# Interleaved start-up with three staging buffers, a rebuilt bank-history function, and a reordered final pair of tiles

A Trainium2 kernel in raw Bass, reviewed for correctness before it was run.

## The reference

~~~python
import numpy as np
import jax
import jax.numpy as jnp
def _softmax(x, axis=-1):
    return jax.nn.softmax(x, axis=axis)
def _gelu(x):
    return jax.nn.gelu(x, approximate=True)
def _silu(x):
    return jax.nn.silu(x)
def _sigmoid(x):
    return jax.nn.sigmoid(x)
def _layernorm(x, axis=-1, eps=1e-05):
    m = jnp.mean(x, axis=axis, keepdims=True)
    v = jnp.var(x, axis=axis, keepdims=True)
    return (x - m) / jnp.sqrt(v + eps)
def _scatter_add(tgt, idx, src, axis=0):
    return tgt.at[idx].add(src)
def _segment_sum(src, seg, n):
    return jax.ops.segment_sum(src, seg, n)
kernel_name = 'mk_dlrm_tower_d1_rec_r8_aaba21'
def setup_inputs(seed: int=0):
    np.random.seed(seed)
    _w = jnp.asarray
    def _rec_inputs():
        import jax
        import jax.numpy as jnp
        _tk = jax.random.key(seed)
        ids = jnp.stack([jax.random.randint(jax.random.fold_in(_tk, 200 + f), (2048,), 0, v, jnp.int32) for f, v in enumerate([125000, 1000, 1250, 1250, 12500, 1250, 12500, 1000, 12500, 12500, 1000, 12500, 1250, 12500, 12500, 12500, 1250, 1000, 1250, 1250, 1000, 1250, 1000, 1250, 1250, 1250])], axis=1)
        tbl_0 = 0.05 * jax.random.normal(jax.random.fold_in(_tk, 500 + 0), (125000, 128), jnp.float32)
        tbl_1 = 0.05 * jax.random.normal(jax.random.fold_in(_tk, 500 + 1), (1000, 128), jnp.float32)
        tbl_2 = 0.05 * jax.random.normal(jax.random.fold_in(_tk, 500 + 2), (1250, 128), jnp.float32)
        tbl_3 = 0.05 * jax.random.normal(jax.random.fold_in(_tk, 500 + 3), (1250, 128), jnp.float32)
        tbl_4 = 0.05 * jax.random.normal(jax.random.fold_in(_tk, 500 + 4), (12500, 128), jnp.float32)
        tbl_5 = 0.05 * jax.random.normal(jax.random.fold_in(_tk, 500 + 5), (1250, 128), jnp.float32)
        tbl_6 = 0.05 * jax.random.normal(jax.random.fold_in(_tk, 500 + 6), (12500, 128), jnp.float32)
        tbl_7 = 0.05 * jax.random.normal(jax.random.fold_in(_tk, 500 + 7), (1000, 128), jnp.float32)
        tbl_8 = 0.05 * jax.random.normal(jax.random.fold_in(_tk, 500 + 8), (12500, 128), jnp.float32)
        tbl_9 = 0.05 * jax.random.normal(jax.random.fold_in(_tk, 500 + 9), (12500, 128), jnp.float32)
        tbl_10 = 0.05 * jax.random.normal(jax.random.fold_in(_tk, 500 + 10), (1000, 128), jnp.float32)
        tbl_11 = 0.05 * jax.random.normal(jax.random.fold_in(_tk, 500 + 11), (12500, 128), jnp.float32)
        tbl_12 = 0.05 * jax.random.normal(jax.random.fold_in(_tk, 500 + 12), (1250, 128), jnp.float32)
        tbl_13 = 0.05 * jax.random.normal(jax.random.fold_in(_tk, 500 + 13), (12500, 128), jnp.float32)
        tbl_14 = 0.05 * jax.random.normal(jax.random.fold_in(_tk, 500 + 14), (12500, 128), jnp.float32)
        tbl_15 = 0.05 * jax.random.normal(jax.random.fold_in(_tk, 500 + 15), (12500, 128), jnp.float32)
        tbl_16 = 0.05 * jax.random.normal(jax.random.fold_in(_tk, 500 + 16), (1250, 128), jnp.float32)
        tbl_17 = 0.05 * jax.random.normal(jax.random.fold_in(_tk, 500 + 17), (1000, 128), jnp.float32)
        tbl_18 = 0.05 * jax.random.normal(jax.random.fold_in(_tk, 500 + 18), (1250, 128), jnp.float32)
        tbl_19 = 0.05 * jax.random.normal(jax.random.fold_in(_tk, 500 + 19), (1250, 128), jnp.float32)
        tbl_20 = 0.05 * jax.random.normal(jax.random.fold_in(_tk, 500 + 20), (1000, 128), jnp.float32)
        tbl_21 = 0.05 * jax.random.normal(jax.random.fold_in(_tk, 500 + 21), (1250, 128), jnp.float32)
        tbl_22 = 0.05 * jax.random.normal(jax.random.fold_in(_tk, 500 + 22), (1000, 128), jnp.float32)
        tbl_23 = 0.05 * jax.random.normal(jax.random.fold_in(_tk, 500 + 23), (1250, 128), jnp.float32)
        tbl_24 = 0.05 * jax.random.normal(jax.random.fold_in(_tk, 500 + 24), (1250, 128), jnp.float32)
        tbl_25 = 0.05 * jax.random.normal(jax.random.fold_in(_tk, 500 + 25), (1250, 128), jnp.float32)
        _rk = jax.random.fold_in(_tk, 7)
        r_dense_features = -0.000520686 + 1.00062 * jax.random.normal(jax.random.fold_in(_rk, 101), (2048, 128), jnp.float32)
        W_top1 = 0.0405887 * jax.random.normal(jax.random.fold_in(_tk, 801), (607, 512), jnp.float32)
        W_top2 = 0.0441942 * jax.random.normal(jax.random.fold_in(_tk, 802), (512, 256), jnp.float32)
        W_top3 = 0.0625 * jax.random.normal(jax.random.fold_in(_tk, 803), (256, 1), jnp.float32)
        b_top1 = jnp.zeros((512,), jnp.float32)
        b_top2 = jnp.zeros((256,), jnp.float32)
        return (r_dense_features, ids, tbl_0, tbl_1, tbl_2, tbl_3, tbl_4, tbl_5, tbl_6, tbl_7, tbl_8, tbl_9, tbl_10, tbl_11, tbl_12, tbl_13, tbl_14, tbl_15, tbl_16, tbl_17, tbl_18, tbl_19, tbl_20, tbl_21, tbl_22, tbl_23, tbl_24, tbl_25, W_top1, b_top1, W_top2, b_top2, W_top3)
    r_dense_features, ids, tbl_0, tbl_1, tbl_2, tbl_3, tbl_4, tbl_5, tbl_6, tbl_7, tbl_8, tbl_9, tbl_10, tbl_11, tbl_12, tbl_13, tbl_14, tbl_15, tbl_16, tbl_17, tbl_18, tbl_19, tbl_20, tbl_21, tbl_22, tbl_23, tbl_24, tbl_25, W_top1, b_top1, W_top2, b_top2, W_top3 = _rec_inputs()
    def _L0_rec_setup():
        import jax, jax.numpy as jnp
        import numpy as np
        B, F, D = (2048, 26, 128)
        key = jax.random.key(seed)
        k1, k2 = jax.random.split(key)
        dense_features = jax.random.normal(k1, (B, D), dtype=jnp.float32)
        sparse_values = jax.random.normal(k2, (B, F, D), dtype=jnp.float32)
        return {'dense_features': dense_features, 'sparse_values': sparse_values}
    _L0_rec_all = _L0_rec_setup()
    _L0_rec_in = {k: v for k, v in _L0_rec_all.items() if k in ()}
    del _L0_rec_all
    return {'r_dense_features': r_dense_features, 'ids': ids, 'tbl_0': tbl_0, 'tbl_1': tbl_1, 'tbl_2': tbl_2, 'tbl_3': tbl_3, 'tbl_4': tbl_4, 'tbl_5': tbl_5, 'tbl_6': tbl_6, 'tbl_7': tbl_7, 'tbl_8': tbl_8, 'tbl_9': tbl_9, 'tbl_10': tbl_10, 'tbl_11': tbl_11, 'tbl_12': tbl_12, 'tbl_13': tbl_13, 'tbl_14': tbl_14, 'tbl_15': tbl_15, 'tbl_16': tbl_16, 'tbl_17': tbl_17, 'tbl_18': tbl_18, 'tbl_19': tbl_19, 'tbl_20': tbl_20, 'tbl_21': tbl_21, 'tbl_22': tbl_22, 'tbl_23': tbl_23, 'tbl_24': tbl_24, 'tbl_25': tbl_25, 'W_top1': W_top1, 'b_top1': b_top1, 'W_top2': W_top2, 'b_top2': b_top2, 'W_top3': W_top3}
def reference(r_dense_features, ids, tbl_0, tbl_1, tbl_2, tbl_3, tbl_4, tbl_5, tbl_6, tbl_7, tbl_8, tbl_9, tbl_10, tbl_11, tbl_12, tbl_13, tbl_14, tbl_15, tbl_16, tbl_17, tbl_18, tbl_19, tbl_20, tbl_21, tbl_22, tbl_23, tbl_24, tbl_25, W_top1, b_top1, W_top2, b_top2, W_top3):
    import jax
    import jax.numpy as jnp
    def _L0_rec_ref(dense_features, sparse_values):
        import jax, jax.numpy as jnp
        import numpy as np
        B, F, D = (2048, 26, 128)
        sd = jnp.einsum('bfd,bd->bf', sparse_values, dense_features)
        ss = jnp.einsum('bfd,bgd->bfg', sparse_values, sparse_values)
        iu, ju = jnp.triu_indices(F, k=1)
        pairs = ss[:, iu, ju]
        return jnp.concatenate([dense_features, sd, pairs], axis=1)
    e = jnp.stack([tbl_0[ids[:, 0]], tbl_1[ids[:, 1]], tbl_2[ids[:, 2]], tbl_3[ids[:, 3]], tbl_4[ids[:, 4]], tbl_5[ids[:, 5]], tbl_6[ids[:, 6]], tbl_7[ids[:, 7]], tbl_8[ids[:, 8]], tbl_9[ids[:, 9]], tbl_10[ids[:, 10]], tbl_11[ids[:, 11]], tbl_12[ids[:, 12]], tbl_13[ids[:, 13]], tbl_14[ids[:, 14]], tbl_15[ids[:, 15]], tbl_16[ids[:, 16]], tbl_17[ids[:, 17]], tbl_18[ids[:, 18]], tbl_19[ids[:, 19]], tbl_20[ids[:, 20]], tbl_21[ids[:, 21]], tbl_22[ids[:, 22]], tbl_23[ids[:, 23]], tbl_24[ids[:, 24]], tbl_25[ids[:, 25]]], axis=1)
    z = _L0_rec_ref(r_dense_features, e)
    z = z.reshape(z.shape[0], -1)
    h = jnp.concatenate([z, r_dense_features], axis=1)
    h = jnp.maximum(h @ W_top1 + b_top1, 0.0)
    h = jnp.maximum(h @ W_top2 + b_top2, 0.0)
    y = h @ W_top3
    return y
_drawn_inputs = setup_inputs
def setup_inputs(seed=0):
    import zlib
    import numpy as np
    out = dict(_drawn_inputs(seed))
    spreads = {'b_top1': (0.0, 0.1), 'b_top2': (0.0, 0.1)}
    factors = {}
    for name, (base, spread) in spreads.items():
        noise = np.random.default_rng([zlib.crc32(name.encode()), seed]).standard_normal(out[name].shape)
        drawn = base * np.exp(spread * noise) if base else spread * noise
        out[name] = jnp.asarray(drawn.astype(out[name].dtype))
    for name, factor in factors.items():
        out[name] = (out[name] * factor).astype(out[name].dtype)
    return out
~~~

## The kernel before

This version passed the check below.

~~~python
from contextlib import ExitStack
import numpy as np
import concourse.bass as bass
from concourse import mybir
F32 = mybir.dt.float32
F32R = mybir.dt.float32r
F16 = mybir.dt.float16
I32 = mybir.dt.int32
ALU = mybir.AluOpType
ACT = mybir.ActivationFunctionType
BATCH = 2048
D = 128
NF = 26
VOCAB = [125000, 1000, 1250, 1250, 12500, 1250, 12500, 1000, 12500, 12500, 1000, 12500, 1250,
         12500, 12500, 12500, 1250, 1000, 1250, 1250, 1000, 1250, 1000, 1250, 1250, 1250]
NP = 7
PICKED = sorted(range(NF), key=lambda f: (VOCAB[f], f))[:NP]
KR = 125
CHS = [VOCAB[f] // KR for f in PICKED]
assert all(VOCAB[f] % KR == 0 and VOCAB[f] <= 2048 for f in PICKED)
GATHERED = [f for f in range(NF) if f not in PICKED]
NV = NF + 1
VECTORS = [NF] + GATHERED + PICKED
NR = 1 + len(GATHERED)
SLOT = 32
P = 128
TILES = BATCH // P
PAIRS_OF_TILES = TILES // 2
H1, H2 = 512, 256
M1, M2 = H1 // P, H2 // P
SHIFTS = NV // 2
NPAIR = NV * SHIFTS
KT = 3
ROWS = NV // KT
KP = ROWS * SHIFTS
WIDE = NV + SHIFTS
GROUP = 4
NG = (NR + GROUP - 1) // GROUP
GROUPS = [list(range(g * GROUP, min(g * GROUP + GROUP, NR))) for g in range(NG)]
GATHERS = [sum(s > 0 for s in slots) for slots in GROUPS]
LOOK = [list(range(k, min(k + 2, NP))) for k in range(0, NP, 2)]
LOOKS = len(LOOK)
LOOK_CH = max(sum(CHS[k] for k in ks) for ks in LOOK)
HOTS = 2
assert LOOKS % HOTS == 0
TBANKS = 3
STAGES = [[[("turn", 0), ("turn", 1)],
           [("turn", 2), ("turn", 3)],
           [("turn", 4)]],
          [[("look", 0), ("turn", 0)],
           [("turn", 1), ("turn", 2)],
           [("look", 1), ("turn", 3), ("look", 2), ("look", 3), ("turn", 4)]]]
LAST_STAGES = [[("turn", 0)], [("turn", 1), ("turn", 2)], [("turn", 3)], [("turn", 4)]]
PASSAGE = [(q, kind, g) for q in range(2) for stage in STAGES[q] for kind, g in stage]
BANK = {x: n % TBANKS for n, x in enumerate(PASSAGE)}
SPREAD_AT = {(0, "turn", 3): 0, (1, "turn", 0): 2, (1, "look", 2): 3}
SPREAD_IN_PRODUCTS = 1
GRAM_BANKS = 2
QUADS = 4
PER_QUAD = P // QUADS
PER_BANK = PER_QUAD // GRAM_BANKS
def pair_rows():
    rows = []
    for i in range(NV):
        for t in range(1, SHIFTS + 1):
            a, b = sorted((VECTORS[i], VECTORS[(i + t) % NV]))
            if b == NF:
                rows.append(D + a)
            else:
                rows.append(D + NF + a * NF - a * (a + 1) // 2 + b - a - 1)
    return rows
def build(nc, dense, ids, ids_picked, tables, w1_pairs, w1_dense, b1, w2, b2, w3, out):
    with ExitStack() as ctx:
        def sb(name, shape, dt=F32):
            return ctx.enter_context(nc.sbuf_tensor(name, shape, dt))
        def sem(name):
            return ctx.enter_context(nc.semaphore(name))
        ident = sb("ident", [P, P])
        w1p = sb("w1p", [KP, KT, H1])
        w1d = sb("w1d", [D, 2, H1])
        w1x = sb("w1x", [D, H1])
        w2s = sb("w2s", [P, M1, H2])
        w3s = sb("w3s", [P, M2])
        b1s = sb("b1s", [P, M1])
        b2s = sb("b2s", [P, M2])
        idx = [sb(f"idx{q}", [P, NF], I32) for q in range(2)]
        rows = [sb(f"rows{q}", [P, NR, D]) for q in range(2)]
        emb = [sb(f"emb{q}", [D, P, SLOT]) for q in range(2)]
        xT = [sb(f"xT{q}", [D, P]) for q in range(2)]
        raw = [sb(f"raw{j}", [KR, max(CHS), D]) for j in range(2)]
        high = [sb(f"high{k}", [KR, CHS[k], D], F32R) for k in range(NP)]
        low = [sb(f"low{k}", [KR, CHS[k], D], F32R) for k in range(NP)]
        row_i = {ch: sb(f"row_i{ch}", [KR, ch], I32) for ch in sorted(set(CHS))}
        row_f = {ch: sb(f"row_f{ch}", [KR, ch]) for ch in sorted(set(CHS))}
        ids_int = sb("ids_int", [P, TILES * NP], I32)
        ids_h = sb("ids_h", [P, 2 * NP], F16)
        ident_h = sb("ident_h", [P, P], F16)
        hot = [sb(f"hot{r}", [KR, LOOK_CH, 2 * P], F32R) for r in range(HOTS)]
        side = sb("side", [D, NP, P])
        gram = sb("gram", [P, SLOT, WIDE])
        packed = sb("packed", [P, NPAIR])
        feat = sb("feat", [KP, KT, P])
        h1 = sb("h1", [P, M1, P])
        h2 = sb("h2", [P, M2, P])
        y_sb = sb("y_sb", [1, P])
        psT = [ctx.enter_context(nc.psum_tensor(f"psT{b}", [P, GROUP, P], F32)) for b in range(TBANKS)]
        psG = ctx.enter_context(nc.psum_tensor("psG", [P, GRAM_BANKS, 512], F32))
        psI = ctx.enter_context(nc.psum_tensor("psI", [P, 2, 2 * P], F32))
        psH1 = ctx.enter_context(nc.psum_tensor("psH1", [P, M1, P], F32))
        psF = ctx.enter_context(nc.psum_tensor("psF", [P, 4, P], F32))
        psH2 = psF
        psY = psF[0:1, KT, :]
        consts_loaded = sem("consts_loaded")
        picks_loaded = sem("picks_loaded")
        ident_zeroed = sem("ident_zeroed")
        ident_ready = sem("ident_ready")
        pads_zeroed = sem("pads_zeroed")
        w1x_ready = sem("w1x_ready")
        ids_loaded = [sem(f"ids_loaded{q}") for q in range(2)]
        dense_loaded = [sem(f"dense_loaded{q}") for q in range(2)]
        gathered = [[sem(f"gathered{q}_{g}") for g in range(NG)] for q in range(2)]
        raw_loaded = [sem(f"raw_loaded{j}") for j in range(2)]
        high_ready = sem("high_ready")
        low_ready = sem("low_ready")
        ident_h_ready = sem("ident_h_ready")
        rows_numbered = sem("rows_numbered")
        row_f_ready = sem("row_f_ready")
        ids_h_ready = sem("ids_h_ready")
        ids_spread = sem("ids_spread")
        hot_ready = sem("hot_ready")
        looked_up = sem("looked_up")
        transposed = sem("transposed")
        turn_moved = sem("turn_moved")
        look_moved = sem("look_moved")
        placed = sem("placed")
        gram_done = sem("gram_done")
        gram_turned = sem("gram_turned")
        packed_ready = sem("packed_ready")
        feat_turned = sem("feat_turned")
        feat_ready = sem("feat_ready")
        l1_done = sem("l1_done")
        h1_ready = sem("h1_ready")
        l2_done = sem("l2_done")
        h2_ready = sem("h2_ready")
        l3_done = sem("l3_done")
        y_copied = sem("y_copied")
        y_stored = sem("y_stored")
        N_CONSTS = 6
        def moved(pair, x):
            q, kind, g = x
            if kind == "look":
                return look_moved, LOOKS * pair + (LOOKS + g + 1)
            return turn_moved, 2 * NG * pair + (NG * q + g + 1)
        def previous(pair, x, looks):
            first = [(1, "look", g) for g in range(LOOKS)]
            past = PASSAGE if not isinstance(pair, int) or pair > 0 else first
            now = [y for y in PASSAGE if looks or y[1] == "turn"]
            now = now[:now.index(x)]
            for these, which in ((now, pair), (past, pair - 1)):
                for y in reversed(these):
                    if BANK[y] == BANK[x]:
                        return moved(which, y)
            return None
        def before(pair, q):
            return (pair, 0) if q else (pair - 1, 1)
        block = ctx.enter_context(nc.Block())
        @block.sync
        def _(sp):
            def load(pair, q, fresh):
                if not fresh:
                    sp.wait_ge(transposed, 2 * NG * pair + (NG * q - NG))
                at = bass.ds((2 * pair + q) * P, P)
                sp.dma_start(idx[q][:, :], ids[at, :]).then_inc(ids_loaded[q], 16)
                sp.dma_start(rows[q][:, 0, :], dense[at, :]).then_inc(dense_loaded[q], 16)
            sp.dma_start(ids_int[:, :], ids_picked).then_inc(picks_loaded, 16)
            load(0, 0, True)
            for k, f in enumerate(PICKED):
                if k == 2:
                    load(0, 1, True)
                if k >= 2:
                    sp.wait_ge(low_ready, k - 1)
                sp.dma_start(raw[k % 2][:, 0:CHS[k], :], tables[f].rearrange("(p c) d -> p c d", c=CHS[k])).then_inc(raw_loaded[k % 2], 16)
            sp.dma_start(w1d[:, :, :], w1_dense).then_inc(consts_loaded, 16)
            sp.dma_start(w1p[:, :, :], w1_pairs).then_inc(consts_loaded, 16)
            sp.dma_start(b1s[:, :], b1).then_inc(consts_loaded, 16)
            sp.dma_start(w2s[:, :, :], w2).then_inc(consts_loaded, 16)
            sp.dma_start(b2s[:, :], b2).then_inc(consts_loaded, 16)
            sp.dma_start(w3s[:, :], w3).then_inc(consts_loaded, 16)
            with sp.Fori(1, PAIRS_OF_TILES) as pair:
                load(pair, 0, False)
                load(pair, 1, False)
        @block.gpsimd
        def _(pool):
            nc.gpsimd.memset(ident[:, :], 0.0).then_inc(ident_zeroed, 1)
            pool.wait_ge(ident_zeroed, 1)
            nc.gpsimd.affine_select(out=ident[:, :], in_=ident[:, :], compare_op=ALU.not_equal, fill=1.0,
                                    base=0, pattern=[[-1, P]], channel_multiplier=1).then_inc(ident_ready, 1)
            for ch in row_i:
                nc.gpsimd.iota(row_i[ch][:, :], pattern=[[1, ch]], base=0, channel_multiplier=ch).then_inc(rows_numbered, 1)
            freed = pool.alloc_register("freed")
            def gather(pair, q, fresh):
                pool.wait_ge(ids_loaded[q], 16 * pair + 16)
                for g, slots in enumerate(GROUPS):
                    if not fresh:
                        pool.wait_ge(transposed, freed)
                        pool.reg_add(freed, freed, 1)
                    for s in slots:
                        if s > 0:
                            f = VECTORS[s]
                            pool.indirect_dma_start(
                                out=rows[q][:, s, :], out_offset=None, in_=tables[f],
                                in_offset=bass.IndirectOffsetOnAxis(ap=idx[q][:, f:f + 1], axis=0),
                            ).then_inc(gathered[q][g], 16)
            gather(0, 0, True)
            gather(0, 1, True)
            pool.reg_mov(freed, 1)
            with pool.Fori(1, PAIRS_OF_TILES) as pair:
                gather(pair, 0, False)
                gather(pair, 1, False)
        @block.scalar
        def _(act):
            def emb_free(pair, q):
                act.wait_ge(gram_done, 2 * pair + (q - 1))
            def move_look(pair, g, fresh):
                bank = psT[BANK[1, "look", g]][:, :, :].rearrange("d (s t) b -> d t s b", t=2)
                act.wait_ge(looked_up, LOOKS * pair + (g + 1))
                if not fresh:
                    emb_free(pair, 0)
                    act.wait_ge(placed, pair)
                ks = LOOK[g]
                nc.scalar.copy(emb[0][:, :, NR + ks[0]:NR + ks[-1] + 1],
                               bank[:, 0, 0:len(ks), :].rearrange("d s b -> d b s"))
                nc.scalar.copy(side[:, ks[0]:ks[-1] + 1, :], bank[:, 1, 0:len(ks), :]).then_inc(look_moved, 1)
            def move_turn(pair, q, g, fresh):
                bank = psT[BANK[q, "turn", g]]
                act.wait_ge(transposed, 2 * NG * pair + (NG * q + g + 1))
                if not fresh:
                    emb_free(pair, q)
                slots = GROUPS[g]
                last = nc.scalar.copy(emb[q][:, :, slots[0]:slots[-1] + 1],
                                      bank[:, 0:len(slots), :].rearrange("d s b -> d b s"))
                if g == 0:
                    if not fresh:
                        act.wait_ge(l1_done, 2 * pair + (q - 1))
                    last = nc.scalar.copy(xT[q][:, :], bank[:, 0, :])
                last.then_inc(turn_moved, 1)
            def fill(pair, q, stage, fresh, looks):
                for kind, g in stage:
                    if kind == "turn":
                        move_turn(pair, q, g, fresh)
                    elif looks:
                        move_look(pair + 1, g, False)
            def take_features(pair, q):
                act.wait_ge(feat_turned, 2 * pair + (q + 1))
                act.wait_ge(l1_done, 2 * pair + q)
                nc.scalar.copy(feat[:, :, :], psF[0:KP, 0:KT, :]).then_inc(feat_ready, 1)
            def hidden1(pair, q):
                act.wait_ge(l1_done, 2 * pair + (q + 1))
                act.wait_ge(l2_done, 2 * pair + q)
                for m in range(M1):
                    nc.scalar.activation(h1[:, m, :], psH1[:, m, :], ACT.Relu,
                                         bias=b1s[:, m:m + 1]).then_inc(h1_ready, 1)
            def hidden2(pair, q):
                act.wait_ge(l2_done, 2 * pair + (q + 1))
                act.wait_ge(l3_done, 2 * pair + q)
                for m in range(M2):
                    nc.scalar.activation(h2[:, m, :], psH2[:, m, :], ACT.Relu,
                                         bias=b2s[:, m:m + 1]).then_inc(h2_ready, 1)
            def results(pair, q, pairs_before):
                act.wait_ge(l3_done, 2 * pair + (q + 1))
                if q == 1 or not isinstance(pairs_before, int) or pairs_before > 0:
                    act.wait_ge(y_stored, 32 * pair + 16 * q)
                nc.scalar.copy(y_sb[:, :], psY).then_inc(y_copied, 1)
                act.wait_ge(y_copied, 2 * pair + (q + 1))
                act.dma_start(out[:, bass.ds((2 * pair + q) * P, P)], y_sb[:, :]).then_inc(y_stored, 16)
            def step(pair, q, fresh, looks):
                fill(pair, q, STAGES[q][0], fresh, looks)
                if not fresh:
                    hidden2(pair - 1, q)
                fill(pair, q, STAGES[q][1], fresh, looks)
                if not fresh:
                    results(pair - 1, q, pair - 1)
                fill(pair, q, STAGES[q][2], fresh, looks)
                if not fresh or q == 1:
                    take_features(*before(pair, q))
                    hidden1(*before(pair, q))
            for k in range(NP):
                act.wait_ge(raw_loaded[k % 2], 16 * (k // 2 + 1))
                nc.scalar.copy(high[k][:, :, :], raw[k % 2][:, 0:CHS[k], :]).then_inc(high_ready, 1)
                if k >= 3 and k % 2 == 1:
                    move_look(0, (k - 3) // 2, True)
            for g in range((NP - 2) // 2, LOOKS):
                move_look(0, g, True)
            step(0, 0, True, True)
            step(0, 1, True, True)
            step(1, 0, False, True)
            step(1, 1, False, True)
            with act.Fori(2, PAIRS_OF_TILES - 1) as pair:
                step(pair, 0, False, True)
                step(pair, 1, False, True)
            final = PAIRS_OF_TILES - 1
            step(final, 0, False, False)
            fill(final, 1, LAST_STAGES[0], False, False)
            hidden2(final - 1, 1)
            results(final - 1, 1, final - 1)
            fill(final, 1, LAST_STAGES[1], False, False)
            take_features(final, 0)
            fill(final, 1, LAST_STAGES[2], False, False)
            hidden1(final, 0)
            fill(final, 1, LAST_STAGES[3], False, False)
            hidden2(final, 0)
            results(final, 0, final)
            take_features(final, 1)
            hidden1(final, 1)
            hidden2(final, 1)
            results(final, 1, final)
            act.wait_ge(y_stored, 16 * TILES)
        @block.vector
        def _(dve):
            def take_ids(pair, fresh):
                if not fresh:
                    dve.wait_ge(ids_spread, LOOKS * pair)
                nc.vector.tensor_copy(ids_h[:, :], ids_int[:, bass.ds(2 * NP * pair, 2 * NP)]).then_inc(ids_h_ready, 1)
            def mark(pair, g, fresh):
                dve.wait_ge(ids_spread, LOOKS * pair + (g + 1))
                if not fresh or g >= HOTS:
                    dve.wait_ge(looked_up, LOOKS * pair + (g + 1 - HOTS))
                at = 0
                for j, k in enumerate(LOOK[g]):
                    ch = CHS[k]
                    last = nc.vector.tensor_tensor(
                        hot[g % HOTS][:, at:at + ch, :], psI[0:KR, j, :].unsqueeze(1).broadcast_to([KR, ch, 2 * P]),
                        row_f[ch][:, :].unsqueeze(2).broadcast_to([KR, ch, 2 * P]), ALU.is_equal)
                    at += ch
                last.then_inc(hot_ready, 1)
            def place(pair, fresh):
                dve.wait_ge(look_moved, LOOKS * pair + LOOKS)
                if not fresh:
                    dve.wait_ge(gram_done, 2 * pair)
                nc.vector.tensor_copy(emb[1][:, :, NR:NR + NP],
                                      side[:, :, :].rearrange("d s b -> d b s")).then_inc(placed, 1)
            def turn_gram(pair, q):
                dve.wait_ge(gram_done, 2 * pair + (q + 1))
                dve.wait_ge(packed_ready, 2 * pair + q)
                for lo, n in ((0, NV), (NV, SHIFTS)):
                    src = psG[:, :, 0:PER_BANK * NV].rearrange("p k (g j) -> p j k g", j=NV)[:, 0:n, :, :]
                    dst = gram[:, :, lo:lo + n].rearrange("p i j -> p j i")
                    nc.vector.transpose(dst, src).then_inc(gram_turned, 1)
                dve.wait_ge(gram_turned, 4 * pair + (2 * q + 2))
                dve.wait_ge(feat_turned, 2 * pair + q)
                src = gram[:, :, :].rearrange("p i j -> p (i j)")[:, 1:NV * (WIDE + 1) + 1]
                src = src.rearrange("p (i j) -> p i j", j=WIDE + 1)[:, :, 0:SHIFTS]
                dst = packed[:, :].rearrange("p (i t) -> p i t", t=SHIFTS)
                nc.vector.tensor_copy(dst, src).then_inc(packed_ready, 1)
            for q in range(2):
                nc.vector.memset(emb[q][:, :, NV:SLOT], 0.0).then_inc(pads_zeroed, 1)
            dve.wait_ge(ident_ready, 1)
            nc.vector.tensor_copy(ident_h[:, :], ident[:, :]).then_inc(ident_h_ready, 1)
            dve.wait_ge(rows_numbered, len(row_i))
            for ch in row_i:
                nc.vector.tensor_copy(row_f[ch][:, :], row_i[ch][:, :]).then_inc(row_f_ready, 1)
            dve.wait_ge(row_f_ready, len(row_i))
            dve.wait_ge(picks_loaded, 16)
            take_ids(0, True)
            for g in range(LOOKS):
                mark(0, g, True)
                for k in LOOK[g]:
                    dve.wait_ge(high_ready, k + 1)
                    nc.vector.tensor_tensor(low[k][:, :, :], raw[k % 2][:, 0:CHS[k], :],
                                            high[k][:, :, :].bitcast(F32), ALU.subtract).then_inc(low_ready, 1)
            def step(pair, q, fresh, looks):
                if q == 0:
                    place(pair, fresh)
                if looks and q == 0:
                    take_ids(pair + 1, False)
                for x in PASSAGE:
                    if looks and x[0] == q and x in SPREAD_AT:
                        mark(pair + 1, SPREAD_AT[x], False)
                if looks and q == 0:
                    mark(pair + 1, SPREAD_IN_PRODUCTS, False)
                turn_gram(pair, q)
            step(0, 0, True, True)
            dve.wait_ge(consts_loaded, 16 * N_CONSTS)
            nc.vector.tensor_tensor(w1x[:, :], w1d[:, 0, :], w1d[:, 1, :], ALU.add).then_inc(w1x_ready, 1)
            step(0, 1, True, True)
            with dve.Fori(1, PAIRS_OF_TILES - 1) as pair:
                step(pair, 0, False, True)
                step(pair, 1, False, True)
            step(PAIRS_OF_TILES - 1, 0, False, False)
            step(PAIRS_OF_TILES - 1, 1, False, False)
        @block.tensor
        def _(pe):
            def spread(pair, g, fresh):
                if g == 0:
                    pe.wait_ge(ids_h_ready, pair + 1)
                if not fresh or g > 0:
                    pe.wait_ge(hot_ready, LOOKS * pair + g)
                for j, k in enumerate(LOOK[g]):
                    for t in range(2):
                        at = NP * t + k
                        last = nc.tensor.matmul(psI[0:KR, j, t * P:(t + 1) * P],
                                                ids_h[:, at:at + 1].broadcast_to([P, KR]),
                                                ident_h[:, :], start=True, stop=True)
                last.then_inc(ids_spread, 1)
            def look(pair, g, fresh):
                pe.wait_ge(hot_ready, LOOKS * pair + (g + 1))
                at = 0
                for j, k in enumerate(LOOK[g]):
                    if fresh:
                        pe.wait_ge(low_ready, k + 1)
                    parts = [(part, c) for part in (high[k], low[k]) for c in range(CHS[k])]
                    for m, (part, c) in enumerate(parts):
                        last = nc.tensor.matmul(psT[BANK[1, "look", g]][:, 2 * j:2 * j + 2, :], part[:, c, :],
                                                hot[g % HOTS][:, at + c, :],
                                                start=(m == 0), stop=(m == len(parts) - 1))
                    at += CHS[k]
                last.then_inc(looked_up, 1)
            def turn(pair, q, g):
                pe.wait_ge(gathered[q][g], (16 * GATHERS[g]) * pair + 16 * GATHERS[g])
                if g == 0:
                    pe.wait_ge(dense_loaded[q], 16 * pair + 16)
                for j, s in enumerate(GROUPS[g]):
                    last = nc.tensor.transpose(psT[BANK[q, "turn", g]][:, j, :], rows[q][:, s, :], ident[:, :])
                last.then_inc(transposed, 1)
            def pass_on(pair, q, stage, looks):
                for kind, g in stage:
                    x = (q, kind, g)
                    if looks and x in SPREAD_AT:
                        spread(pair + 1, SPREAD_AT[x], False)
                    if (kind == "turn" or looks) and previous(pair, x, looks) is not None:
                        pe.wait_ge(*previous(pair, x, looks))
                    if kind == "turn":
                        turn(pair, q, g)
                    elif looks:
                        look(pair + 1, g, False)
            def products(pair, q, bank):
                if bank == 0:
                    pe.wait_ge(*moved(pair, (q, "turn", NG - 1)))
                    if q == 0:
                        pe.wait_ge(look_moved, LOOKS * pair + LOOKS)
                    else:
                        pe.wait_ge(placed, pair + 1)
                    pe.wait_ge(gram_turned, 4 * pair + 2 * q)
                for g in range(PER_BANK):
                    for c in range(QUADS):
                        b = c * PER_QUAD + bank * PER_BANK + g
                        last = nc.tensor.matmul(
                            psG[c * SLOT:(c + 1) * SLOT, bank, g * NV:(g + 1) * NV],
                            emb[q][:, b, :], emb[q][:, b, 0:NV], start=True, stop=True)
                if bank == GRAM_BANKS - 1:
                    last.then_inc(gram_done, 1)
            def turn_features(pair, q):
                pe.wait_ge(packed_ready, 2 * pair + (q + 1))
                pe.wait_ge(y_copied, 2 * pair + q)
                for k in range(KT):
                    last = nc.tensor.transpose(psF[0:KP, k, :], packed[:, k * KP:(k + 1) * KP], ident[:, :])
                last.then_inc(feat_turned, 1)
            def layer1_dense(pair, q):
                pe.wait_ge(h1_ready, (2 * M1) * pair + M1 * q)
                for m in range(M1):
                    nc.tensor.matmul(psH1[:, m, :], w1x[:, m * P:(m + 1) * P], xT[q][:, :],
                                     start=(m == 0), stop=False)
            def layer1(pair, q):
                pe.wait_ge(feat_ready, 2 * pair + (q + 1))
                for m in range(M1):
                    for k in range(KT):
                        last = nc.tensor.matmul(psH1[:, m, :], w1p[:, k, m * P:(m + 1) * P], feat[:, k, :],
                                                start=False, stop=(m == M1 - 1 and k == KT - 1))
                last.then_inc(l1_done, 1)
            def layer2(pair, q):
                for m in range(M2):
                    for k in range(M1):
                        if m == 0:
                            pe.wait_ge(h1_ready, (2 * M1) * pair + (M1 * q + (k + 1)))
                        last = nc.tensor.matmul(psH2[:, m, :], w2s[:, k, m * P:(m + 1) * P], h1[:, k, :],
                                                start=(k == 0), stop=(k == M1 - 1))
                last.then_inc(l2_done, 1)
            def layer3(pair, q):
                pe.wait_ge(h2_ready, (2 * M2) * pair + (M2 * q + M2))
                for k in range(M2):
                    last = nc.tensor.matmul(psY, w3s[:, k:k + 1], h2[:, k, :],
                                            start=(k == 0), stop=(k == M2 - 1))
                last.then_inc(l3_done, 1)
            def step(pair, q, fresh, looks):
                pass_on(pair, q, STAGES[q][0], looks)
                if not fresh:
                    layer2(pair - 1, q)
                pass_on(pair, q, STAGES[q][1], looks)
                if not fresh:
                    layer3(pair - 1, q)
                pass_on(pair, q, STAGES[q][2], looks)
                if fresh and q == 1:
                    pe.wait_ge(consts_loaded, 16 * N_CONSTS)
                    pe.wait_ge(w1x_ready, 1)
                if not fresh or q == 1:
                    layer1_dense(*before(pair, q))
                    turn_features(*before(pair, q))
                products(pair, q, 0)
                if not fresh or q == 1:
                    layer1(*before(pair, q))
                if looks and q == 0:
                    spread(pair + 1, SPREAD_IN_PRODUCTS, False)
                products(pair, q, 1)
            pe.wait_ge(ident_h_ready, 1)
            spread(0, 0, True)
            for g in range(LOOKS):
                if g < LOOKS - 1:
                    spread(0, g + 1, True)
                shared = [h for h in range(g) if BANK[1, "look", h] == BANK[1, "look", g]]
                if shared:
                    pe.wait_ge(look_moved, shared[-1] + 1)
                look(0, g, True)
            pe.wait_ge(pads_zeroed, 2)
            step(0, 0, True, True)
            step(0, 1, True, True)
            with pe.Fori(1, PAIRS_OF_TILES - 1) as pair:
                step(pair, 0, False, True)
                step(pair, 1, False, True)
            final = PAIRS_OF_TILES - 1
            step(final, 0, False, False)
            pass_on(final, 1, LAST_STAGES[0], False)
            layer2(final - 1, 1)
            layer3(final - 1, 1)
            pass_on(final, 1, LAST_STAGES[1], False)
            layer1_dense(final, 0)
            turn_features(final, 0)
            pass_on(final, 1, LAST_STAGES[2], False)
            layer1(final, 0)
            pass_on(final, 1, LAST_STAGES[3], False)
            layer2(final, 0)
            products(final, 1, 0)
            layer3(final, 0)
            products(final, 1, 1)
            layer1_dense(final, 1)
            turn_features(final, 1)
            layer1(final, 1)
            layer2(final, 1)
            layer3(final, 1)
def kernel(**inputs):
    from concourse import bacc
    from concourse.bass_utils import run_bass_kernel_spmd
    w1 = np.asarray(inputs["W_top1"])
    w2 = np.asarray(inputs["W_top2"])
    w3 = np.asarray(inputs["W_top3"])
    arrays = {
        "dense": np.asarray(inputs["r_dense_features"]),
        "ids": np.asarray(inputs["ids"]),
        "w1_pairs": w1[pair_rows()].reshape(KT, KP, H1).transpose(1, 0, 2),
        "w1_dense": np.stack([w1[:D], w1[-D:]], axis=1),
        "b1": np.asarray(inputs["b_top1"]).reshape(M1, P).T,
        "w2": w2.reshape(M1, P, H2).transpose(1, 0, 2),
        "b2": np.asarray(inputs["b_top2"]).reshape(M2, P).T,
        "w3": w3.reshape(M2, P).T,
    }
    arrays["ids_picked"] = arrays["ids"][:, PICKED].reshape(TILES, P, NP).transpose(1, 0, 2).reshape(P, -1)
    for f in range(NF):
        arrays[f"tbl_{f}"] = np.asarray(inputs[f"tbl_{f}"])
    arrays = {k: np.ascontiguousarray(v) for k, v in arrays.items()}
    nc = bacc.Bacc("TRN2", target_bir_lowering=False, num_devices=1)
    arg = {k: nc.dram_tensor(k, v.shape, mybir.dt.from_np(v.dtype), kind="ExternalInput").ap()
           for k, v in arrays.items()}
    out = nc.dram_tensor("y", [1, BATCH], F32, kind="ExternalOutput").ap()
    build(nc, arg["dense"], arg["ids"], arg["ids_picked"], [arg[f"tbl_{f}"] for f in range(NF)], arg["w1_pairs"],
          arg["w1_dense"], arg["b1"], arg["w2"], arg["b2"], arg["w3"], out)
    r = run_bass_kernel_spmd(nc, [arrays], core_ids=[0])
    return r.results[0]["y"].reshape(BATCH, 1)
~~~

## The change

The start-up phase used to run all four table look-ups and only then transpose the first tile. It now interleaves both in one order, `FIRST`, which PE and ACT both follow, with the high/low splits of the tables spread among the moves. A third `raw` buffer lets table loads run further ahead. `previous` now builds an explicit history of who last used each transpose bank, and the last pair of tiles reorders `layer3`, `turn_features` and `results` to shorten waits.

~~~diff
--- before.py
+++ after.py
@@ -50,8 +50,12 @@
           [[("look", 0), ("turn", 0)],
            [("turn", 1), ("turn", 2)],
            [("look", 1), ("turn", 3), ("look", 2), ("look", 3), ("turn", 4)]]]
 LAST_STAGES = [[("turn", 0)], [("turn", 1), ("turn", 2)], [("turn", 3)], [("turn", 4)]]
+FIRST = [("look", 0), ("turn", 0), ("turn", 1), ("look", 1), ("turn", 2), ("look", 2), ("look", 3),
+         ("turn", 3), ("turn", 4)]
+SPLIT_BEFORE = {("look", 0): [0, 1, 2, 3], ("turn", 0): [4], ("look", 1): [5], ("look", 2): [6]}
+RAWS = 3
 PASSAGE = [(q, kind, g) for q in range(2) for stage in STAGES[q] for kind, g in stage]
 BANK = {x: n % TBANKS for n, x in enumerate(PASSAGE)}
 SPREAD_AT = {(0, "turn", 3): 0, (1, "turn", 0): 2, (1, "look", 2): 3}
 SPREAD_IN_PRODUCTS = 1
@@ -86,9 +90,9 @@
         idx = [sb(f"idx{q}", [P, NF], I32) for q in range(2)]
         rows = [sb(f"rows{q}", [P, NR, D]) for q in range(2)]
         emb = [sb(f"emb{q}", [D, P, SLOT]) for q in range(2)]
         xT = [sb(f"xT{q}", [D, P]) for q in range(2)]
-        raw = [sb(f"raw{j}", [KR, max(CHS), D]) for j in range(2)]
+        raw = [sb(f"raw{j}", [KR, max(CHS), D]) for j in range(RAWS)]
         high = [sb(f"high{k}", [KR, CHS[k], D], F32R) for k in range(NP)]
         low = [sb(f"low{k}", [KR, CHS[k], D], F32R) for k in range(NP)]
         row_i = {ch: sb(f"row_i{ch}", [KR, ch], I32) for ch in sorted(set(CHS))}
         row_f = {ch: sb(f"row_f{ch}", [KR, ch]) for ch in sorted(set(CHS))}
@@ -118,9 +122,9 @@
         w1x_ready = sem("w1x_ready")
         ids_loaded = [sem(f"ids_loaded{q}") for q in range(2)]
         dense_loaded = [sem(f"dense_loaded{q}") for q in range(2)]
         gathered = [[sem(f"gathered{q}_{g}") for g in range(NG)] for q in range(2)]
-        raw_loaded = [sem(f"raw_loaded{j}") for j in range(2)]
+        raw_loaded = [sem(f"raw_loaded{j}") for j in range(RAWS)]
         high_ready = sem("high_ready")
         low_ready = sem("low_ready")
         ident_h_ready = sem("ident_h_ready")
         rows_numbered = sem("rows_numbered")
@@ -151,16 +155,20 @@
             if kind == "look":
                 return look_moved, LOOKS * pair + (LOOKS + g + 1)
             return turn_moved, 2 * NG * pair + (NG * q + g + 1)
         def previous(pair, x, looks):
-            first = [(1, "look", g) for g in range(LOOKS)]
-            past = PASSAGE if not isinstance(pair, int) or pair > 0 else first
-            now = [y for y in PASSAGE if looks or y[1] == "turn"]
-            now = now[:now.index(x)]
-            for these, which in ((now, pair), (past, pair - 1)):
-                for y in reversed(these):
-                    if BANK[y] == BANK[x]:
-                        return moved(which, y)
+            if isinstance(pair, int) and pair == 0:
+                history = [((1, "look", g), -1) if kind == "look" else ((0, "turn", g), 0)
+                           for kind, g in FIRST]
+                if looks:
+                    history += [(y, 0) for y in PASSAGE if y[0] == 1]
+            else:
+                history = [(y, pair - 1) for y in PASSAGE]
+                history += [(y, pair) for y in PASSAGE if looks or y[1] == "turn"]
+            at = max(n for n, (y, _) in enumerate(history) if y == x)
+            for y, which in reversed(history[:at]):
+                if BANK[y] == BANK[x]:
+                    return moved(which, y)
             return None
         def before(pair, q):
             return (pair, 0) if q else (pair - 1, 1)
         block = ctx.enter_context(nc.Block())
@@ -176,11 +184,11 @@
             load(0, 0, True)
             for k, f in enumerate(PICKED):
                 if k == 2:
                     load(0, 1, True)
-                if k >= 2:
-                    sp.wait_ge(low_ready, k - 1)
-                sp.dma_start(raw[k % 2][:, 0:CHS[k], :], tables[f].rearrange("(p c) d -> p c d", c=CHS[k])).then_inc(raw_loaded[k % 2], 16)
+                if k >= RAWS:
+                    sp.wait_ge(low_ready, k + 1 - RAWS)
+                sp.dma_start(raw[k % RAWS][:, 0:CHS[k], :], tables[f].rearrange("(p c) d -> p c d", c=CHS[k])).then_inc(raw_loaded[k % RAWS], 16)
             sp.dma_start(w1d[:, :, :], w1_dense).then_inc(consts_loaded, 16)
             sp.dma_start(w1p[:, :, :], w1_pairs).then_inc(consts_loaded, 16)
             sp.dma_start(b1s[:, :], b1).then_inc(consts_loaded, 16)
             sp.dma_start(w2s[:, :, :], w2).then_inc(consts_loaded, 16)
@@ -283,16 +291,16 @@
                 fill(pair, q, STAGES[q][2], fresh, looks)
                 if not fresh or q == 1:
                     take_features(*before(pair, q))
                     hidden1(*before(pair, q))
-            for k in range(NP):
-                act.wait_ge(raw_loaded[k % 2], 16 * (k // 2 + 1))
-                nc.scalar.copy(high[k][:, :, :], raw[k % 2][:, 0:CHS[k], :]).then_inc(high_ready, 1)
-                if k >= 3 and k % 2 == 1:
-                    move_look(0, (k - 3) // 2, True)
-            for g in range((NP - 2) // 2, LOOKS):
-                move_look(0, g, True)
-            step(0, 0, True, True)
+            for kind, g in FIRST:
+                for k in SPLIT_BEFORE.get((kind, g), []):
+                    act.wait_ge(raw_loaded[k % RAWS], 16 * (k // RAWS + 1))
+                    nc.scalar.copy(high[k][:, :, :], raw[k % RAWS][:, 0:CHS[k], :]).then_inc(high_ready, 1)
+                if kind == "look":
+                    move_look(0, g, True)
+                else:
+                    move_turn(0, 0, g, True)
             step(0, 1, True, True)
             step(1, 0, False, True)
             step(1, 1, False, True)
             with act.Fori(2, PAIRS_OF_TILES - 1) as pair:
@@ -301,12 +309,12 @@
             final = PAIRS_OF_TILES - 1
             step(final, 0, False, False)
             fill(final, 1, LAST_STAGES[0], False, False)
             hidden2(final - 1, 1)
+            fill(final, 1, LAST_STAGES[1], False, False)
             results(final - 1, 1, final - 1)
-            fill(final, 1, LAST_STAGES[1], False, False)
+            fill(final, 1, LAST_STAGES[2], False, False)
             take_features(final, 0)
-            fill(final, 1, LAST_STAGES[2], False, False)
             hidden1(final, 0)
             fill(final, 1, LAST_STAGES[3], False, False)
             hidden2(final, 0)
             results(final, 0, final)
@@ -365,9 +373,9 @@
             for g in range(LOOKS):
                 mark(0, g, True)
                 for k in LOOK[g]:
                     dve.wait_ge(high_ready, k + 1)
-                    nc.vector.tensor_tensor(low[k][:, :, :], raw[k % 2][:, 0:CHS[k], :],
+                    nc.vector.tensor_tensor(low[k][:, :, :], raw[k % RAWS][:, 0:CHS[k], :],
                                             high[k][:, :, :].bitcast(F32), ALU.subtract).then_inc(low_ready, 1)
             def step(pair, q, fresh, looks):
                 if q == 0:
                     place(pair, fresh)
@@ -502,30 +510,36 @@
                     spread(pair + 1, SPREAD_IN_PRODUCTS, False)
                 products(pair, q, 1)
             pe.wait_ge(ident_h_ready, 1)
             spread(0, 0, True)
-            for g in range(LOOKS):
-                if g < LOOKS - 1:
+            for kind, g in FIRST:
+                if kind == "look" and g < LOOKS - 1:
                     spread(0, g + 1, True)
-                shared = [h for h in range(g) if BANK[1, "look", h] == BANK[1, "look", g]]
-                if shared:
-                    pe.wait_ge(look_moved, shared[-1] + 1)
-                look(0, g, True)
+                x = (1 if kind == "look" else 0, kind, g)
+                if previous(0, x, False) is not None:
+                    pe.wait_ge(*previous(0, x, False))
+                if kind == "look":
+                    look(0, g, True)
+                else:
+                    turn(0, 0, g)
+            spread(1, 0, False)
             pe.wait_ge(pads_zeroed, 2)
-            step(0, 0, True, True)
+            products(0, 0, 0)
+            spread(1, 1, False)
+            products(0, 0, 1)
             step(0, 1, True, True)
             with pe.Fori(1, PAIRS_OF_TILES - 1) as pair:
                 step(pair, 0, False, True)
                 step(pair, 1, False, True)
             final = PAIRS_OF_TILES - 1
             step(final, 0, False, False)
             pass_on(final, 1, LAST_STAGES[0], False)
             layer2(final - 1, 1)
+            pass_on(final, 1, LAST_STAGES[1], False)
             layer3(final - 1, 1)
-            pass_on(final, 1, LAST_STAGES[1], False)
+            pass_on(final, 1, LAST_STAGES[2], False)
+            turn_features(final, 0)
             layer1_dense(final, 0)
-            turn_features(final, 0)
-            pass_on(final, 1, LAST_STAGES[2], False)
             layer1(final, 0)
             pass_on(final, 1, LAST_STAGES[3], False)
             layer2(final, 0)
             products(final, 1, 0)
~~~

## The check

The check is the build for the chip, then a run in the instruction-level simulator with its race detector on. The run must end, and the outputs must be finite and agree with the reference within bounds. The ways it can end:

A. it passes
B. a data race: two accesses to the same memory (SBUF, PSUM or DRAM) that nothing orders, a PSUM bank conflict among them
C. a semaphore race: a wait that different increments can meet, or an increment or clear that is not ordered with a wait and can change what the wait sees
D. deadlock or hang: instructions wait on each other for ever, whether the build finds the cycle, the simulator stops, or the run times out
E. NaN or inf turns up in an output or on the way
F. wrong values: finite, but they differ from the reference by more than the check allows
G. a read of memory that was never written or still holds another tile's data, or an access out of bounds
H. the build refuses the kernel: no space, an operand or instruction that the hardware rules do not allow, or a check of the builder such as low-precision accumulation
I. the chip stops the program with an error

## The review, before the run

**Transpose banks at start-up (highest risk).** `BANK` comes from `PASSAGE`, so `FIRST` uses these banks: look0 2, turn0 0, turn1 1, look1 0, turn2 2, look2 2, look3 0, turn3 0, turn4 1. `previous(0, x, False)` then gives these waits:
- look0, turn0 and turn1 need none.
- look1 waits for turn_moved ≥ 1, and turn2 for look_moved ≥ 1.
- look2 waits for turn_moved ≥ 3, and look3 for look_moved ≥ 2.
- turn3 waits for look_moved ≥ 4, and turn4 for turn_moved ≥ 2.

Each names the true last user of its bank. `moved(-1, look g)` evaluates to g+1, which matches ACT's count.

**Hand-over to `step(0, 1)`.** The `max` picks the second appearance of each look.
- look0 waits for look_moved ≥ 3, because look2 was last in bank 2.
- turn0 and turn1 wait for turn_moved ≥ 4 and ≥ 5; turn2 waits for look_moved ≥ 5.
- look1 waits for turn_moved ≥ 6, turn3 for ≥ 7, look2 for ≥ 8.
- look3 waits for look_moved ≥ 6, and turn4 for turn_moved ≥ 9.

For pair ≥ 1, the last users in the past passage are look3, turn4 and look2 of q=1. These hold for pair 0 as well. The final pair filters looks out of the current passage only, which is right.

**Raw buffers.** Table k overwrites `raw[k % RAWS]` after `low_ready` ≥ k−2, which means table k−3 was subtracted. That subtraction itself waited for `high_ready`, so ACT's read is also ordered. ACT waits for `16 * (k // RAWS + 1)`: 16, 16, 16, 32, 32, 32, 48. SP, ACT and DVE all use the new modulus. `SPLIT_BEFORE` covers 0 to 6 in ascending order.

**Start-up deadlock.**
- ACT's split 3, before its first move, needs low_ready ≥ 1. DVE reaches that after mark 0, which needs only spread 0.
- look(0,0) needs low_ready ≥ 2. Split 4 needs ≥ 2.
- Split 5 needs ≥ 3, after mark 1; spread 1 is issued before look 0.
- Split 6 needs ≥ 4. Mark 2 needs looked_up ≥ 1 and mark 3 needs ≥ 2.
- look3 needs low_ready ≥ 7, and split 6 precedes move_look 2.

No cycle appears.

**After the first turns.** `spread(1, 0, False)` waits for ids_h_ready ≥ 2. DVE supplies it after `place`, which needs only look_moved ≥ 4. `products(0,0,0)` waits for turn_moved ≥ 5 and look_moved ≥ 4. `spread(1, 1, False)` keeps its old place between the product halves. Spread counts still reach eight by the end of the first pair.

**Final pair.** `psF` is shared by `psH2`, `psY` and the feature transposes.
- `layer3(final-1,1)` waits for all of h2_ready.
- `turn_features(final,0)` waits for y_copied ≥ 2·final, which `results(final-1,1)` gives. ACT issues that before `fill(LAST_STAGES[2])`.
- On PE, turn3 precedes `turn_features`; on ACT, move turn3 precedes `take_features`. The orders match.
- turn4 needs turn3 moved, which is already done.
- `layer1_dense` now follows the transposes but writes `psH1`, a different bank, so its accumulation is not disturbed.
- `h1`, `h2` and `feat` keep their waits on l2_done, l3_done and l1_done.

**Space.** The third raw buffer adds 5120 bytes per partition. The total is about 195,000 bytes, below the roughly 208 KiB usable on trn2 (the Trainium skill's SBUF page). PSUM stays at eight banks, and there is one more semaphore.

**Other inputs.**
- `ident` reaches PE through ident_h_ready.
- Pads are zeroed before `products` through pads_zeroed. The first ACT writes of `emb[0]` follow looked_up.
- `transposed` still rises in group order, so Pool's `freed` and SP's `transposed` waits still mean the same thing.
- Arithmetic is unchanged.

The place deserving least trust is the hand-written agreement of `FIRST`, `SPLIT_BEFORE` and `previous` at start-up. Worked through, it closes.

A 0.91, B 0.03, C 0.01, D 0.02, E 0.005, F 0.01, G 0.005, H 0.01, I 0.00

Forecast: A.

## The result

The version passed the check.

## An earlier try

An earlier version of this change deadlocked:

~~~text
DeadlockException: Deadlock detected!
simulate(): machine quiescent with 17 timeline(s) still parked — deadlock:
  core 0 I-251: parked on SemWait { wait: SyncWait { sync_type: semaphore, id: 106, ant_name: Some("ids_loaded0"), wait_mode: sem_ge_reg, wait_value: None, wait_reg: Some("Pool_tmp_248") }, receive_overhead_ns: 8 }
  core 0 I-2746: parked on SemWait { wait: SyncWait { sync_type: semaphore, id: 132, ant_name: Some("transposed"), wait_mode: sem_ge_reg, wait_value: None, wait_reg: Some("SP_tmp_81") }, receive_overhead_ns: 0 }
  core 0 I-399: parked on SemWait { wait: SyncWait { sync_type: semaphore, id: 131, ant_name: Some("looked_up"), wait_mode: sem_ge_imm, wait_value: Some(1), wait_reg: None }, receive_overhead_ns: 8 }
  core 0 I-400: parked on DeviceAcquire { device: Engine { engine: Activation, component: WAIT_STAGE }, role: OTHER, parts: DeviceParts { mask: 65535, mode: 0 } }
  core 0 I-402: parked on DeviceAcquire { device: Engine { engine: Activation, component: WAIT_STAGE }, role: OTHER, parts: DeviceParts { mask: 65535, mode: 0 } }
[cut]
~~~

From that version to this one:

~~~diff
--- before.py
+++ after.py
@@ -159,7 +159,7 @@
             if isinstance(pair, int) and pair == 0:
                 history = [((1, "look", g), -1) if kind == "look" else ((0, "turn", g), 0)
                            for kind, g in FIRST]
-                if x[0] == 1:
+                if looks:
                     history += [(y, 0) for y in PASSAGE if y[0] == 1]
             else:
                 history = [(y, pair - 1) for y in PASSAGE]
~~~

## Which parts matter

Each of these was run through the same check:

- the change without its part at lines 90 to 122 (from `raw = [sb(f"raw{j}", [KR, max(CHS), D]) for j in range(2)]`) of the kernel before: was refused by the build ("IndexError: list index out of range /   line 577, in kernel: build(nc, arg["dense"], arg["ids"], arg["ids_picked"], [arg[f"tbl_{f}"] for f in range(NF)], arg["w1_pairs"], /   line 175, in build: @block.sync")
- the change without its part at lines 155 to 182 (from `first = [(1, "look", g) for g in range(LOOKS)]`) of the kernel before: was refused by the build ("ValueError: (1, 'look', 0) is not in list /   line 573, in kernel: build(nc, arg["dense"], arg["ids"], arg["ids_picked"], [arg[f"tbl_{f}"] for f in range(NF)], arg["w1_pairs"], /   line 395, in build: @block.tensor")
- the change without its part at lines 287 to 294 (from `for k in range(NP):`) of the kernel before: deadlocked ("DeadlockException: Deadlock detected! / simulate(): machine quiescent with 18 timeline(s) still parked — deadlock: /   core 0 I-1045: parked on SemWait { wait: SyncWait { sync_type: semaphore, id: 133, ant_name: Some("turn_moved"), wait_mode: sem_ge_imm, wait_value: Some(1), wait_reg: None }, receive_overhead_ns: 12 }")

## Why

**Bank history at start-up.** PE and ACT now follow one list, `FIRST`. PE asks `previous(0, x, False)` who used the `psT` bank last. From `BANK`, the start-up banks in `FIRST` order are 2, 0, 1, 0, 2, 2, 0, 0, 1. The waits are therefore:
- none for look 0, turn 0 and turn 1
- turn_moved ≥ 1 for look 1
- look_moved ≥ 1 for turn 2
- turn_moved ≥ 3 for look 2
- look_moved ≥ 2 for look 3
- look_moved ≥ 4 for turn 3
- turn_moved ≥ 2 for turn 4

Each counts moves that precede it in `FIRST`, so those moves do not themselves need the blocked instruction; the splits that stand between them were traced in the review.

**The small slip, shown by the earlier try.** Looks carry q = 1 even at start-up, and `at = max(...)` picks the latest entry equal to `x`. With `if x[0] == 1:`, the second passage was appended during start-up too.
- For look 0 the search then began at its second appearance and found look 2 in bank 2, giving look_moved ≥ 3.
- On PE that wait stands before `look(0, 0, True)`, the first increment of `looked_up`.
- On ACT, `move_look` waits `looked_up` before its own copies, which make the first increment of `look_moved`.
- So PE waits for ACT, and ACT for PE. The tool shows ACT's side, `looked_up` with `wait_value: Some(1)`. PE's line is not printed; it is counted out here from the code.

`if looks:` separates the two uses: start-up passes False, and `step(0, 1, True, True)` passes True. Changing that one line turned the deadlock into a pass.

**ACT's order.** Without the part at lines 287 to 294 the run deadlocked, with a waiter on `turn_moved` ≥ 1. That is PE before look 1. Read from the code, that version had two blocking faults.
- The old loop runs `move_look(0, 1, True)` before any turn. PE's turn 0 precedes look 1, but its move on ACT would come after look 1's, so each waits for the other.
- Before that, ACT at k = 5 waits `raw_loaded[1]` ≥ 48. With three buffers only tables 1 and 4 land in that buffer, which gives 32.

ACT's own parked line is not shown, and the run does not separate the two faults.

**Raw buffers.** SP waits `low_ready, k + 1 - RAWS` before table k replaces table k−3. DVE's subtraction of k−3 followed `high_ready`, so both readers are finished. ACT's waits are 16, 16, 16, 32, 32, 32, 48. Leaving out the list sizes only gives an `IndexError` at build.

**Splits among the moves.** `SPLIT_BEFORE` puts tables 0 to 3 before look 0, 4 before turn 0, 5 before look 1 and 6 before look 2. Look g's tables are thus always split before ACT moves look g. Placing tables 3, 4 and 5 all after look 1 would block, since PE's look 1 needs `low_ready` ≥ 4 (not run).

**Final pair.** `turn_features(final, 0)` overwrites the bank of `psH2`, after y_copied ≥ 2·final. `results(final - 1, 1, final - 1)` supplies that before ACT's `LAST_STAGES[2]`, and PE needs nothing later from ACT at that point. `layer1_dense` writes `psH1`, a different bank.

**Not settled.** Leaving out lines 155 to 182 was refused with `ValueError: (1, 'look', 0) is not in list`, because the old function drops looks when `looks` is False. That part also holds SP's loop, which was not tested by itself. The final-pair reorder and the moved `spread(1, 0, False)` were not left out singly either. Their safety rests on reading plus the pass.

## On a chip

The pass does not show whether the new order is faster, nor the rounding of the F32R high and low parts on silicon; nothing shown covers either. The Trainium skill's page "PSUM — Partial Sum Buffer" says that two engines in the same bank and quadrant at once raise an error, and that colliding reads can return wrong data, so on a chip the bank reuse rests on the same semaphore waits traced in the code.

## The review in hindsight

The forecast of A was right. The deciding step was evaluating `previous` for every entry of `FIRST`: "look0, turn0 and turn1 need none." The earlier try fails at exactly this point, because there look 0 would have had to wait for look_moved ≥ 3. The second useful step was doing the same for the hand-over, where "The `max` picks the second appearance of each look."

A real but small gap is that the review gives both results without naming what separates them. The same look tuple is looked up twice for pair 0, and only `if looks:` decides whether the second appearance exists. That guard deserved a line of its own, since the looks' start-up waits change with it.

The deadlock trace of splits, marks and looks holds when recounted. So does the space figure: the listed tensors come to 195,032 bytes per partition.

## What to carry to other kernels

When a function derives waits from a history, evaluate it at every call site, above all where the same key stands in the history twice; picking the later entry too early can make an engine wait for work that depends on its own later instructions. When a start-up order is rewritten, check that both engines walk the same order and that each wait counts only moves earlier in it. When a buffer ring changes size, change the list, the index, the per-buffer semaphore counts and the producer's reuse wait together: a stale list was refused by the build, while a run that kept a stale consumer loop, old order and modulus together, deadlocked.
